# A change to a kernel

A Trainium2 kernel in raw Bass. Each change is traced through the code before it is run; then its result is given, and at the end why.

## The inputs

From the reference program:

~~~python
kernel_name = 'mk_gps_d1_gnn_r32_7830a0'
~~~

The reference program's inputs, by name, type and shape:

~~~text
x: float32 [3125, 256]
src: int32 [53125]
dst: int32 [53125]
edge_type_64: int32 [53125]
L0_gnn_query_emb: float32 [256]
L0_gnn_Wq: float32 [256, 256]
L0_gnn_bq: float32 [256]
L0_gnn_Wk: float32 [256, 256]
L0_gnn_bk: float32 [256]
L0_gnn_Wv: float32 [256, 256]
L0_gnn_bv: float32 [256]
L0_gnn_rel_w: float32 [64, 64]
L0_gnn_Wo: float32 [256, 256]
L0_gnn_bo: float32 [256]
L0_gnn_gamma: float32 [256]
L0_gnn_beta: float32 [256]
L0_mix_Wq: float32 [256, 256]
L0_mix_Wkv: float32 [512, 256]
L0_mix_Wproj: float32 [256, 256]
L0_mix_bproj: float32 [256]
L0_ffn_gate_w: float32 [256, 8]
L0_ffn_gate_b: float32 [8]
L0_ffn_W1: float32 [8, 256, 512]
L0_ffn_b1: float32 [8, 512]
L0_ffn_W2: float32 [8, 512, 256]
L0_ffn_b2: float32 [8, 256]
~~~

## The kernel

This version passes the check below. Parts that the changes do not touch are left out, as marked.

~~~python
from contextlib import ExitStack
import concourse.bass as bass
from concourse import mybir
F32 = mybir.dt.float32
BF16 = mybir.dt.bfloat16
I32 = mybir.dt.int32
ALU = mybir.AluOpType
ACT = mybir.ActivationFunctionType
AX = mybir.AxisListType
P = 128
N = 3125
C = 256
NT = (N + P - 1) // P
E_REAL = 53125
ET = (E_REAL + P - 1) // P
H, D = 4, 64
NREL = 64
MD = 32
NS = ET + NT - 1
SC = 4
SP_ = NS // SC
G = 4
NG = NS // G
UN = 10
RG = 5
# ... lines 26 to 32 stand in the diff
        self.eng, self.sem, self.base, self.n, self.per = eng, sem, base, 0, per
    def __call__(self, ins):
        ins.then_inc(self.sem, 1)
        self.n += 1
        self.eng.wait_ge(self.sem, self.base + self.n)
    def close(self):
        assert self.per is None or self.n == self.per, (self.n, self.per)
def wait(eng, sem, count):
    if isinstance(count, int) and count <= 0:
        return
    eng.wait_ge(sem, count)
# ... lines 44 to 46 left out
def load_values(nc, engine, ap, high):
    return nc.values_load_multi_w_load_instructions(ap, engines=(engine,), min_val=0, max_val=high,
                                                    skip_runtime_bounds_check_because="the step list holds node blocks only")[1]
def phase_project(nc, sem, T, d):
    s_ld, s_x, s_id, s_one, s_v, s_sq, s_a, s_p = (sem("pj_" + n) for n in
        ("loads", "x", "iota", "constants", "vector", "variance", "deviation", "pool"))
    s_xn, s_t, s_tc, s_mm, s_r, s_e, s_vb, s_k, s_qf, s_q3, s_kvb, s_ctx = (sem("pj_" + n) for n in
# ... lines 54 to 56 left out
    X, W, WQM, rstd, nmr = T["X"], T["W"], T["WQM"], T["rstd"], T["nmr"]
# ... lines 58 to 60 left out
    with nc.Block() as block:
        @block.sync
        def _(sp):
# ... lines 64 to 81 left out
        def _(pool):
# ... lines 83 to 98 left out
        def _(v):
# ... lines 100 to 103 left out
            q(v.tensor_copy(T["iota_f"][:, :], T["iota_i"][:, :]))
            q(v.tensor_copy(T["iota_p"][:, :], T["iota_pi"][:, :]))
            q(v.tensor_copy(T["mask"][:, :], T["node_i"][:, :]))
            q(v.tensor_scalar(T["mask"][:, :], T["mask"][:, :], float(N), None, ALU.is_lt))
            v.tensor_scalar(T["ident"][:, :], T["iota_f"][:, :], T["iota_p"][:, 0:1], None, ALU.is_equal).then_inc(s_one, 1)
# ... lines 109 to 125 left out
            q(v.tensor_copy(T["bias"][:, 0:512], ps_n[:, 0, 0, :]))
            q(v.tensor_copy(T["bias"][:, 512:768], ps_n[:, 0, 1, 0:256]))
            q(v.tensor_scalar(T["bias"][:, 0:C], T["bias"][:, 0:C], 0.125, None, ALU.mult))
# ... lines 129 to 133 left out
                q(v.tensor_copy(vb[:, h, :, P:P + 1], T["onesr"][:, 0:2].unsqueeze(2)))
# ... lines 135 to 144 left out
                v.tensor_tensor(kvb[:, h, 0:C], ps_n[:, h, 0, C:2 * C], T["bias"][:, C:2 * C], ALU.add).then_inc(s_kvb, 1)
                v.wait_ge(s_e, i + 1)
                v.tensor_tensor(kvb[:, h, C:2 * C], ps_n[:, h, 1, 0:C], T["bias"][:, 2 * C:3 * C], ALU.add).then_inc(s_kvb, 1)
                v.scalar_tensor_tensor(out=T["QT"][:, :, i * P:(i + 1) * P], in0=ps_n[:, h, 2, C:2 * C].rearrange("p (a c) -> p a c", a=2),
                                       scalar=0.0, in1=ex[:, h, C:2 * C].rearrange("p (a c) -> p a c", a=2), op0=ALU.max, op1=ALU.add).then_inc(s_v, 1)
# ... lines 150 to 163 left out
        def _(a):
# ... lines 165 to 186 left out
        def _(pe):
# ... lines 188 to 197 left out
            def turn(i, h):
                pe.wait_ge(s_xn, i + 1)
                wait(pe, s_tc, i)
                pe.transpose(ps_t[:, 0, :], xnb[:, i % 3, 0:P], T["ident"][:, :])
                pe.transpose(ps_t[:, 1, :], xnb[:, i % 3, P:C], T["ident"][:, :]).then_inc(s_t, 1)
# ... lines 203 to 232 left out
def phase_steps(nc, sem, T, d):
    s_ld, s_v, s_io, s_pe, s_cp, s_g, s_st, s_rdy, s_tr, s_ev = (sem("st_" + n) for n in
        ("loads", "vector", "iota", "products", "copied", "gathered", "stored", "ready", "transposed", "evac"))
    EI, rows, DL = T["EI"], T["rows"], T["DL"]
    with nc.Block() as block:
        @block.sync
        def _(sp):
            sp.dma_start(T["last_i"][0:1, :], d["edges"][:, P - 1:P].rearrange("t a -> a t"), allow_slow_non_contiguous=True).then_inc(s_ld, 16)
            sp.wait_ge(s_rdy, 2)
            for c in range(SC):
                sp.dma_start(d["dl_rows"][c * SP_:(c + 1) * SP_, :], rows[0:SP_, 0, c, :]).then_inc(s_st, 16)
                sp.dma_start(d["ty_rows"][c * SP_:(c + 1) * SP_, :], rows[0:SP_, 1, c, :]).then_inc(s_st, 16)
            sp.wait_ge(s_st, 2 * SC * 16)
        @block.gpsimd
        def _(pool):
            pool.iota(T["t_i"][0:1, :], [[1, ET]], base=0, channel_multiplier=0).then_inc(s_io, 1)
            pool.iota(T["s_i"][:, :], [[SP_, SC]], base=0, channel_multiplier=1).then_inc(s_io, 1)
            pool.wait_ge(s_cp, 1)
            for c in range(SC):
                pool.indirect_dma_start(EI[0:SP_, c, :], None, d["edges"], bass.IndirectOffsetOnAxis(ap=T["tI"][0:SP_, c:c + 1], axis=0)).then_inc(s_g, 16)
        @block.vector
        def _(v):
# ... lines 255 to 296 left out
        def _(pe):
            pe.wait_ge(s_rdy, 1)
            pe.matmul(T["ps_a"][:, 0:ET], T["onesr"][0:1, :], T["st"][0:1, :], start=True, stop=True).then_inc(s_pe, 1)
            pe.wait_ge(s_v, 12)
            for c in range(SC):
                m = pe.transpose(T["ps_a"][0:1, c * SP_:(c + 1) * SP_], T["bS"][0:SP_, c:c + 1], T["ident"][0:SP_, 0:SP_])
            m.then_inc(s_pe, 1)
            pe.wait_ge(s_rdy, 2)
            for c in range(SC):
                pe.transpose(T["ps_a"][:, c * SP_:(c + 1) * SP_], T["srow"][0:SP_, c, :], T["ident"][0:SP_, 0:SP_])
                m = pe.transpose(T["ps_b"][:, c * SP_:(c + 1) * SP_], DL[0:SP_, c, :], T["ident"][0:SP_, 0:SP_])
            m.then_inc(s_pe, 1)
# ... lines 309 to 319 left out
def gather_rows(pool, table, ixs, rows, s_ix, s_g):
    def group(j, u):
        pool.wait_ge(s_ix, UN * j + u + 1)
        pool.nop(nofuse=True)
        for k in range(G):
            c0 = ((u % RG) * G + k) * C
# ... lines 326 to 330 left out
def phase_scores(nc, sem, T, d):
    s_bc = [sem(f"sc_rows{h}") for h in range(2)]
    s_g = [[sem(f"sc_gathered{h}{k}") for k in range(G)] for h in range(RG)]
    s_ix, s_oh, s_q, s_ku, s_pr, s_done, s_ld, s_rel = (sem("sc_" + n) for n in
        ("indices", "onehots", "products", "modified", "multiplied", "reduced", "loads", "relations"))
    with nc.Block() as block:
        @block.sync
        def _(sp):
            sp.dma_start(T["rel"][:, :], d["g_rel_w"]).then_inc(s_ld, 16)
            def group(j, u):
                g, h = UN * j + u, u % 2
                wait(sp, s_oh, 2 * g - 2)
                sp.dma_start(T["dlb"][:, h, :], d["dl_rows"][bass.ds(g * G, G), :].rearrange("s e -> (s e)").unsqueeze(0).broadcast_to([P, G * P])).then_inc(s_bc[h], 16)
                sp.dma_start(T["tyb"][:, h, :], d["ty_rows"][bass.ds(g * G, G), :].rearrange("s e -> (s e)").unsqueeze(0).broadcast_to([NREL, G * P])).then_inc(s_bc[h], 16)
            each_group(sp, group)
        @block.scalar
        def _(a):
            each_group(a, lambda j, u: feed_group(a, T, T["ixs"], s_ix, s_ku, UN * j + u, u))
        @block.gpsimd
        def _(pool):
            gather_rows(pool, d["ktab"], T["ixs"], T["KG"], s_ix, s_g)
        @block.tensor
        def _(pe):
            pe.wait_ge(s_rel, 6)
            def group(j, u):
# ... lines 356 to 358 left out
                at = load_values(nc, mybir.EngineType.PE, T["qRow"][0:1, bass.ds(g * G, G)], (NT - 1) * 3 * C)
# ... lines 360 to 369 left out
        def _(v):
# ... lines 371 to 378 left out
            def onehots(j, u):
# ... lines 380 to 425 left out
def phase_softmax_weights(nc, sem, T, d):
    s_v, s_pe, s_in, s_lr, s_e, s_c, s_x, s_ev = (sem("sm_" + n) for n in
# ... lines 428 to 431 left out
    def flat(t):
# ... lines 433 to 435 left out
    with nc.Block() as block:
        @block.tensor
        def _(pe):
# ... lines 439 to 458 left out
        def _(a):
            a.wait_ge(s_in, 1)
            a.activation(ST[0:R, :, :], ST[0:R, :, :], ACT.Exp).then_inc(s_x, 1)
        @block.vector
        def _(v):
# ... lines 464 to 497 left out
def phase_aggregate(nc, sem, T, d):
    s_g = [[sem(f"ag_gathered{h}{k}") for k in range(G)] for h in range(RG)]
    s_ix, s_oh, s_w, s_wc, s_o, s_acc = (sem("ag_" + n) for n in ("indices", "onehots", "weighted", "weights", "products", "added"))
    A = C + H
    WV = T["WV"]
    with nc.Block() as block:
        @block.scalar
        def _(a):
            def group(j, u):
                g, h = UN * j + u, u % 2
                feed_group(a, T, T["ixv"], s_ix, s_w, g, u)
                wait(a, s_o, (g - 1) * G)
                a.copy(WV[:, h, :, C:A], T["S"][:, bass.ds(g * G * H, G * H)].rearrange("p (k h) -> p k h", h=H)).then_inc(s_wc, 1)
            each_group(a, group)
        @block.gpsimd
        def _(pool):
            gather_rows(pool, d["vtab"], T["ixv"], T["VG"], s_ix, s_g)
        @block.tensor
        def _(pe):
            def group(j, u):
                g, h = UN * j + u, u % 2
                pe.wait_ge(s_oh, (g + 1) * G)
                pe.wait_ge(s_w, g + 1)
                pe.wait_ge(s_wc, g + 1)
                wait(pe, s_acc, (g - 1) * G + 1)
                for k in range(G):
                    pe.matmul(T["ps_o"][:, h * G + k, 0:A], T["PM"][:, h, k, :], WV[:, h, k, :], start=True, stop=True).then_inc(s_o, 1)
            each_group(pe, group)
        @block.vector
        def _(v):
            v.memset(T["ACC"][:, :], 0.0).then_inc(s_acc, 1)
            def weigh(j, u):
                g, h = UN * j + u, u % 2
                wait(v, s_o, (g - 1) * G)
                for k in range(G):
                    v.tensor_scalar(T["PM"][:, h, k, :], T["iota_f"][:, :], T["DC"][:, bass.ds(g * G + k, 1)], None, ALU.is_equal).then_inc(s_oh, 1)
                for k in range(G):
                    v.wait_ge(s_g[u % RG][k], landed(j, u))
                v.tensor_tensor(WV[:, h, :, 0:C].rearrange("p k (x d) -> p k x d", d=D),
                                T["VG"][:, (u % RG) * G * C:(u % RG + 1) * G * C].rearrange("p (k x d) -> p k x d", d=D, x=H),
                                T["S"][:, bass.ds(g * G * H, G * H)].rearrange("p (k x) -> p k x", x=H).unsqueeze(3).broadcast_to([P, G, H, D]), ALU.mult).then_inc(s_w, 1)
            def add(j, u):
                g, h = UN * j + u, u % 2
                at = load_values(nc, mybir.EngineType.DVE, T["aRow"][0:1, bass.ds(g * G, G)], (NT - 1) * A)
                for k in range(G):
                    v.wait_ge(s_o, g * G + k + 1)
                    v.wait_ge(s_acc, g * G + k + 1)
                    acc = T["ACC"][:, bass.ds(at[k], A)]
                    v.tensor_tensor(acc, acc, T["ps_o"][:, h * G + k, 0:A], ALU.add).then_inc(s_acc, 1)
            weigh(0, 0)
            for u in range(1, UN):
                weigh(0, u)
                add(0, u - 1)
            with v.Fori(1, NG // UN, 1) as j:
                weigh(j, 0)
                add(j - 1, UN - 1)
                for u in range(1, UN):
                    weigh(j, u)
# ... lines 556 to 565 stand in the diff
    X, rstd, nmr, QT, ACC, Y, VB = (T[n] for n in ("X", "rstd", "nmr", "QT", "ACC", "Y", "VB"))
    ps_t2, ps_y, mT = T["ps_t2"], T["ps_y"], T["mT"]
    CH = [(n0, min(512, NT * P - n0)) for n0 in range(0, NT * P, 512)]
    acc3 = ACC[:, :].rearrange("p (t a) -> p t a", a=A)
    def chunk(t, c):
        return t[:, c * CT_:(c + 1) * CT_, :]
    def over_chunk(row):
        return row.unsqueeze(1).broadcast_to([P, CT_, C])
    with nc.Block() as block:
        @block.sync
        def _(sp):
            sp.dma_start(T["WP"][:, :, :], d["m_WprojT"].rearrange("(k p) n -> p k n", p=P)).then_inc(s_ld, 16)
            for c in range(NC_):
                sp.dma_start(chunk(VB, c), d["vtab"][c * CT_ * P:(c + 1) * CT_ * P, :].rearrange("(t p) c -> p t c", p=P)).then_inc(s_vt, 16)
            for n in ("gamma", "beta"):
                sp.dma_start(T[n][:, :], d["g_" + n].rearrange("(a n) -> a n", a=1).broadcast_to([P, C])).then_inc(s_ld, 16)
            for j, n in enumerate(("g_bo", "m_bproj")):
                sp.dma_start(T["bias2"][:, j, :], d[n].rearrange("(a n) -> a n", a=1).broadcast_to([P, C])).then_inc(s_ld, 16)
# ... lines 584 to 589 stand in the diff
            pool.iota(T["rank_i"][:, :], [[-1, NEXP]], base=NEXP, channel_multiplier=0).then_inc(s_i, 1)
            pool.iota(T["bd_e"][:, :], [[1, P]], base=0, channel_multiplier=0).then_inc(s_i, 1)
            pool.wait_ge(s_ld, 16 * 8)
            pool.tensor_tensor(T["bias2"][:, 1, :], T["bias2"][:, 1, :], T["beta"][:, :], ALU.add).then_inc(s_i, 1)
            pool.wait_ge(s_i, 4)
            for c in range(NC_):
                pool.wait_ge(s_xn, (c + 1) * CT_)
                pool.tensor_tensor(chunk(Y, c), chunk(Y, c), over_chunk(T["bias2"][:, 0, :]), ALU.add).then_inc(s_pb, 1)
                pool.tensor_tensor(chunk(X, c), chunk(X, c), over_chunk(T["bias2"][:, 1, :]), ALU.add).then_inc(s_pb, 1)
            for c in range(NC_):
                pool.wait_ge(s_yn, (c + 1) * CT_)
                pool.tensor_tensor(chunk(Y, c), chunk(Y, c), over_chunk(T["gamma"][:, :]), ALU.mult).then_inc(s_yg, 1)
        @block.vector
        def _(v):
            q = Seq(v, s_v)
            v.wait_ge(s_i, 3)
            q(v.tensor_copy(T["rank"][:, :], T["rank_i"][:, :]))
# ... lines 607 to 609 left out
            for a in range(2):
                q(v.tensor_scalar(T["KS"][:, a, :], T["BD"][:, :], T["CTX"][:, a, P:P + 1], None, ALU.mult))
                v.tensor_tensor(T["CB"][:, a, :], T["CTX"][:, a, 0:P], T["BD"][:, :], ALU.mult).then_inc(s_c, 1)
# ... lines 613 to 615 left out
            v.tensor_copy(T["M"][:, :, :], T["ps_s2"][:, :].rearrange("p (a c) -> p a c", a=2)).then_inc(s_m, 1)
# ... lines 617 to 626 left out
            def messages(c):
# ... lines 628 to 650 left out
            def inverse_deviation(k):
# ... lines 652 to 660 left out
                v.tensor_scalar(nmr[:, :], nmr[:, :], -1.0, None, ALU.mult).then_inc(s_sq, 1)
            inverse_deviation(1)
            v.wait_ge(s_q, NT)
            for c in range(NC_):
                v.wait_ge(s_yg, c + 1)
                q(v.tensor_tensor(chunk(X, c), chunk(X, c), chunk(Y, c), ALU.add))
                for t in range(c * CT_, (c + 1) * CT_):
                    v.bn_stats(T["stats2"][:, t, :], X[:, t, :]).then_inc(s_v, 1)
                q.n += CT_
            inverse_deviation(2)
            v.wait_ge(s_sq, 4)
            for i in range(NT):
                v.tensor_scalar(Y[:, i, :], X[:, i, :], rstd[:, i:i + 1], nmr[:, i:i + 1], ALU.mult, ALU.add).then_inc(s_xf, 1)
            v.wait_ge(s_gl, NT)
            LG, mx, eq = T["LG"], T["mx"], T["eq"]
            b3 = lambda t: t[:, :].unsqueeze(2).broadcast_to([P, NT, NEXP])
            q(v.tensor_tensor(LG[:, :, :], T["ps_s2"][:, 0:NT * NEXP].rearrange("p (t e) -> p t e", e=NEXP),
                              T["gb"][:, :].unsqueeze(1).broadcast_to([P, NT, NEXP]), ALU.add))
            q(v.tensor_reduce(mx[:, :], LG[:, :, :], AX.X, ALU.max))
            v.tensor_tensor(LG[:, :, :], LG[:, :, :], b3(mx), ALU.subtract).then_inc(s_sq, 1)
            v.wait_ge(s_a, 3)
# ... lines 682 to 697 stand in the diff
            for i in range(NT):
                a.activation(Y[:, i, :], X[:, i, :], ACT.Identity, scale=rstd[:, i:i + 1], bias=nmr[:, i:i + 1]).then_inc(s_xn, 1)
            for i in range(NT):
                a.wait_ge(s_t, i + 1)
                wait(a, s_y, i - 1)
                a.copy(mT[:, i % 2, :, :], ps_t2[:, i % 2, 0:C].rearrange("p (k n) -> p k n", k=2)).then_inc(s_tc, 1)
            a.wait_ge(s_sq, 1)
            a.activation(rstd[:, :], rstd[:, :], ACT.Sqrt).then_inc(s_a, 1)
            a.wait_ge(s_sq, 2)
            for i in range(NT):
                a.activation(Y[:, i, :], Y[:, i, :], ACT.Identity, scale=rstd[:, i:i + 1], bias=nmr[:, i:i + 1]).then_inc(s_yn, 1)
            a.wait_ge(s_sq, 3)
# ... lines 710 to 716 stand in the diff
        def _(pe):
            pe.wait_ge(s_c, 2)
            for a in range(2):
                m = pe.transpose(T["ps_s2"][:, a * P:(a + 1) * P], T["CB"][:, a, :], T["ident"][:, :])
            m.then_inc(s_pe, 1)
            pe.wait_ge(s_ld, 16 * 8)
            pe.wait_ge(s_ct, 1)
            for a in range(2):
                m = pe.matmul(T["ps_s2"][:, a * C:(a + 1) * C], T["CT"][:, a, :], T["WP"][:, a, :], start=True, stop=True)
            m.then_inc(s_pe, 1)
            for j, (a, n0, w) in enumerate([(a, n0, w) for a in range(2) for n0, w in CH]):
                wait(pe, s_ra, j - 1)
                pe.matmul(T["ps_d"][:, j % 2, 0:w], T["KS"][:, a, :], QT[:, a, n0:n0 + w], start=True, stop=True).then_inc(s_nd, 1)
            pe.wait_ge(s_m, 1)
            pe.wait_ge(s_ra, 2 * len(CH))
            def turn(n, rows):
                for k in range(2):
                    m = pe.transpose(ps_t2[:, n % 2, k * P:(k + 1) * P], rows[:, k * P:(k + 1) * P], T["ident"][:, :])
                m.then_inc(s_t, 1)
            def turn_messages(i):
                pe.wait_ge(s_ms, i // CT_ + 1)
                wait(pe, s_tc, i - 1)
                turn(i, acc3[:, i, 0:C])
            turn_messages(0)
            for i in range(NT):
                if i + 1 < NT:
                    turn_messages(i + 1)
                pe.wait_ge(s_tc, i + 1)
                wait(pe, s_q, i - 2)
# ... lines 746 to 748 left out
                    m = pe.matmul(ps_y[:, i % 3, C:2 * C], QT[:, k, i * P:(i + 1) * P], T["M"][:, k, :], start=(k == 0), stop=(k == 1))
                m.then_inc(s_y, 1)
            def turn_normed(i):
                pe.wait_ge(s_xf, i + 1)
                pe.wait_ge(s_tc, NT + i - 1)
                turn(i, Y[:, i, :])
            turn_normed(0)
            for i in range(NT):
                if i + 1 < NT:
# ... lines 758 to 856 stand in the diff
    d["ktab"] = nc.dram_tensor("ktab", (NT * P, C), F32).ap()
# ... lines 858 to 863 stand in the diff
        T = {}
        def sbuf(stack, spec):
            for n, (shape, dt) in spec.items():
                T[n] = stack.enter_context(nc.sbuf_tensor(n, list(shape), dt))
# ... lines 868 to 877 stand in the diff
                sbuf(ph, {"W": ((P, 2, 5 * C), F32), "WQM": ((P, 2, C), F32), "brow": ((1, 3 * C), F32), "qe": ((P, 2), F32),
                          "qbc": ((P, 2, P), F32), "bias": ((P, 3 * C), F32), "stats": ((P, NT, 6), F32), "qf": ((P, 2, C), F32), "mv": ((P, NT, 2), F32),
                          "xnb": ((P, 3, C), F32), "xnT": ((P, 2, 2, P), F32), "kvb": ((P, 2, 2 * C), F32),
                          "ex": ((P, 2, 2 * C), F32), "kb": ((P, 2, C), F32), "vb": ((P, 2, 2, P + 1), F32), "mask": ((P, NT), F32),
                          "iota_i": ((P, P), I32), "iota_pi": ((P, 1), I32), "node_i": ((P, NT), I32)})
                psum(ph, {"ps_n": ((P, 2, 3, 512), F32), "ps_t": ((P, 2, P), F32), "ps_c": ((P, 2, P + 1), F32)})
                phase_project(nc, sem, T, d)
            sbuf(gnn, {"SRC": ((P, NS), I32), "DC": ((P, NS), F32), "qRow": ((1, NS), I32), "aRow": ((1, NS), I32), "penf": ((P, SC, P), F32),
                       "penb": ((P, SC, P), F32), "valid": ((P, SC, P), F32), "S": ((P, NS * H), F32)})
            with ExitStack() as ph:
# ... lines 888 to 892 left out
                phase_steps(nc, sem, T, d)
            with ExitStack() as ph:
# ... lines 895 to 899 left out
                phase_scores(nc, sem, T, d)
            with ExitStack() as ph:
# ... lines 902 to 905 left out
                phase_softmax_weights(nc, sem, T, d)
            with ExitStack() as ph:
                sbuf(ph, {"VG": ((P, RG * G * C), F32), "WV": ((P, 2, G, C + H), F32), "PM": ((P, 2, G, P), F32), "ixv": ((P, RG, G), I32)})
                psum(ph, {"ps_o": ((P, 2 * G, 512), F32)})
                phase_aggregate(nc, sem, T, d)
            if dbg == "S":
                s_o = sem("s_o")
                with nc.Block() as block:
                    @block.sync
                    def _(sp):
                        sp.dma_start(d["out_S"], T["S"][:, :]).then_inc(s_o, 16)
# ... lines 917 to 923 stand in the diff
                      "bd_o": ((P, P), I32), "bd_e": ((P, P), I32), "BD": ((P, P), F32), "KS": ((P, 2, P), F32),
# ... lines 925 to 939 stand in the diff
    import numpy as np
    g = {k: np.ascontiguousarray(v) for k, v in inputs.items()}
    a = {}
    a["x"] = np.concatenate([g["x"], np.zeros((NT * P - N, C), np.float32)])
    npad = ET * P - E_REAL
    pad = np.full((npad,), PADDST, np.int32)
    dst = np.concatenate([np.full((1,), -1, np.int32), g["dst"], pad, pad[:1]])
    z = np.zeros((npad,), np.int32)
# ... lines 948 to 970 left out
~~~

## The check

Each version is built for the chip and then run in the instruction-level simulator with its race detector on. The run must end, and the outputs must be finite and agree with the reference within bounds. A version can fail by a data race, a semaphore race, a deadlock, NaN or inf, wrong values, a read of memory that it has not written, or a refusal by the build. The simulator fills memory that was never written with NaN and refuses most reads of bytes that still belong to an earlier tile.

## Change 1, to the kernel above

~~~diff
--- before.py
+++ after.py
@@ -26,7 +26,14 @@
 BIG = 1.0e30
 EPS = 1.0e-5
 NEXP, HID = 8, 512
+HC = HID // P
+W1C = 2 * HID + HC
+SLOTS = 256
+NTILE = (2 * N + NEXP * (SLOTS - 1)) // SLOTS
+UE = 4
+NSLOT = NTILE * SLOTS
 PADDST = 4095
+assert NTILE % UE == 0 and N % P != 0
 assert SC * SP_ == NS and NG * G == NS and NG % UN == 0 and UN % RG == 0 and UN % 2 == 0
 class Seq:
     def __init__(self, eng, sem, base=0, per=None):
@@ -556,10 +563,10 @@
                     add(j, u - 1)
             add(NG // UN - 1, UN - 1)
 def phase_combine(nc, sem, T, d):
-    s_ld, s_vt, s_i, s_v, s_c, s_pe, s_ct, s_m, s_a, s_t, s_tc, s_y, s_q, s_sq, s_xf, s_nd, s_ra, s_gl, s_ms, s_xn, s_pb, s_yn, s_yg = (sem("cb_" + n) for n in
+    s_ld, s_vt, s_i, s_v, s_c, s_pe, s_ct, s_m, s_a, s_t, s_tc, s_y, s_q, s_sq, s_xf, s_nd, s_ra, s_gl, s_ms, s_xn, s_pb, s_yn, s_yg, s_xt = (sem("cb_" + n) for n in
         ("loads", "v_rows", "iota", "vector", "context", "context_turned", "context_copied", "mix_matrix", "scalar",
          "turned", "turned_copied", "rows", "mixed", "variance", "normed", "denominators", "reciprocals", "logits",
-         "messages", "first_normed", "biases_added", "second_normed", "scaled"))
+         "messages", "first_normed", "biases_added", "second_normed", "scaled", "rows_stored"))
     A = C + H
     CT_ = 5
     NC_ = NT // CT_
@@ -584,6 +591,10 @@
             sp.dma_start(T["Wo"][:, :, :], d["g_Wo"].rearrange("(k p) n -> p k n", p=P)).then_inc(s_ld, 16)
             sp.dma_start(T["GW"][:, :, :], d["f_gate_w"].rearrange("(k p) n -> p k n", p=P)).then_inc(s_ld, 16)
             sp.dma_start(T["gb"][:, :], d["f_gate_b"].rearrange("(a n) -> a n", a=1).broadcast_to([P, NEXP])).then_inc(s_ld, 16)
+            for c in range(NC_):
+                sp.wait_ge(s_xf, (c + 1) * CT_)
+                sp.dma_start(d["xtab"][c * CT_ * P:(c + 1) * CT_ * P, :].rearrange("(t p) c -> p t c", p=P), chunk(Y, c)).then_inc(s_xt, 16)
+            sp.wait_ge(s_xt, 16 * NC_)
         @block.gpsimd
         def _(pool):
             pool.iota(T["bd_o"][:, :], [[0, P]], base=0, channel_multiplier=1).then_inc(s_i, 1)
@@ -682,16 +693,14 @@
             q(v.tensor_reduce(mx[:, :], LG[:, :, :], AX.X, ALU.add))
             q(v.reciprocal(mx[:, :], mx[:, :]))
             q(v.tensor_tensor(LG[:, :, :], LG[:, :, :], b3(mx), ALU.mult))
-            q(v.memset(T["CW"][:, :, :], 0.0))
             for r in range(2):
-                q(v.tensor_reduce(mx[:, :], LG[:, :, :], AX.X, ALU.max))
-                q(v.tensor_tensor(eq[:, :, :], LG[:, :, :], b3(mx), ALU.is_equal))
+                top, sel = T["PV"][:, r, :], T["SEL"][:, r, :, :]
+                q(v.tensor_reduce(top, LG[:, :, :], AX.X, ALU.max))
+                q(v.tensor_tensor(eq[:, :, :], LG[:, :, :], top.unsqueeze(2).broadcast_to([P, NT, NEXP]), ALU.is_equal))
                 q(v.tensor_tensor(eq[:, :, :], eq[:, :, :], T["rank"][:, :].unsqueeze(1).broadcast_to([P, NT, NEXP]), ALU.mult))
-                q(v.tensor_reduce(T["fr"][:, :], eq[:, :, :], AX.X, ALU.max))
-                q(v.tensor_tensor(eq[:, :, :], T["rank"][:, :].unsqueeze(1).broadcast_to([P, NT, NEXP]), b3(T["fr"]), ALU.is_equal))
-                q(v.tensor_tensor(T["sel"][:, :, :], eq[:, :, :], LG[:, :, :], ALU.mult))
-                q(v.tensor_tensor(T["CW"][:, :, :], T["CW"][:, :, :], T["sel"][:, :, :], ALU.add))
-                q(v.tensor_scalar(eq[:, :, :], eq[:, :, :], -2.0, None, ALU.mult))
+                q(v.tensor_reduce(mx[:, :], eq[:, :, :], AX.X, ALU.max))
+                q(v.tensor_tensor(sel, T["rank"][:, :].unsqueeze(1).broadcast_to([P, NT, NEXP]), b3(mx), ALU.is_equal))
+                q(v.tensor_scalar(eq[:, :, :], sel, -2.0, None, ALU.mult))
                 q(v.tensor_tensor(LG[:, :, :], LG[:, :, :], eq[:, :, :], ALU.add))
         @block.scalar
         def _(a):
@@ -710,7 +719,8 @@
             a.activation(rstd[:, :], rstd[:, :], ACT.Sqrt).then_inc(s_a, 1)
             for i in range(NT):
                 a.wait_ge(s_t, NT + i + 1)
-                a.copy(T["XF"][:, :, i * P:(i + 1) * P], ps_t2[:, i % 2, 0:C].rearrange("p (k n) -> p k n", k=2)).then_inc(s_tc, 1)
+                wait(a, s_gl, i - 1)
+                a.copy(mT[:, i % 2, :, :], ps_t2[:, i % 2, 0:C].rearrange("p (k n) -> p k n", k=2)).then_inc(s_tc, 1)
             a.wait_ge(s_sq, 5)
             a.activation(T["LG"][:, :, :], T["LG"][:, :, :], ACT.Exp).then_inc(s_a, 1)
         @block.tensor
@@ -758,99 +768,256 @@
                     turn_normed(i + 1)
                 pe.wait_ge(s_tc, NT + i + 1)
                 for k in range(2):
-                    m = pe.matmul(T["ps_s2"][:, i * NEXP:(i + 1) * NEXP], T["XF"][:, k, i * P:(i + 1) * P], T["GW"][:, k, :],
+                    m = pe.matmul(T["ps_s2"][:, i * NEXP:(i + 1) * NEXP], mT[:, i % 2, k, :], T["GW"][:, k, :],
                                   start=(k == 0), stop=(k == 1))
                 m.then_inc(s_gl, 1)
-def phase_experts(nc, sem, T, d):
-    s_w = [sem(f"ex_weights{h}") for h in range(2)]
-    s_b, s_h, s_hg, s_y, s_acc, s_ct, s_cc, s_o = (sem("ex_" + n) for n in
-        ("b2", "hidden", "activated", "rows", "added", "weights_turned", "weights_copied", "stored"))
-    TC = 5
-    NCH, CW_ = NT // TC, TC * P
-    HC = HID // P
-    X, XF = T["X"], T["XF"]
+def phase_route(nc, sem, T, d):
+    s_ld, s_i, s_v, s_m, s_pe, s_oh, s_mm, s_inv = (sem("rt_" + n) for n in
+        ("loads", "iota", "vector", "chosen", "counts", "onehots", "placed", "slots"))
+    s_w = sem("rt_weights")
+    SEL, M, TE, INC, posf = (T[n] for n in ("SEL", "Msel", "TE", "INC", "posf"))
+    NA = 2 * NT
+    NB = NSLOT // P
+    ps_m, ps_inv = T["ps_m"], T["ps_inv"]
     with nc.Block() as block:
         @block.sync
         def _(sp):
-            sp.dma_start(T["b2"][:, :], d["f_b2"]).then_inc(s_b, 16)
             for e in range(NEXP):
-                if e >= 2:
-                    sp.wait_ge(s_acc, NT + (e - 1) * NT)
-                sp.dma_start(T["W1"][:, e % 2, :, :], d["f_W1"][e].rearrange("(k p) n -> p k n", p=P)).then_inc(s_w[e % 2], 16)
-                sp.dma_start(T["W2"][:, e % 2, :, :], d["f_W2"][e].rearrange("(k p) n -> p k n", p=P)).then_inc(s_w[e % 2], 16)
-                sp.dma_start(T["b1"][:, e % 2, :], d["f_b1"][e].rearrange("(k p) -> p k", p=P), allow_slow_non_contiguous=True).then_inc(s_w[e % 2], 16)
-            sp.wait_ge(s_acc, NT * (NEXP + 1))
-            for t in range(NT):
-                r = min(P, N - t * P)
-                sp.dma_start(d["out"][t * P:t * P + r, :], X[0:r, t, :]).then_inc(s_o, 16)
-            sp.wait_ge(s_o, 16 * NT)
+                w1 = T["W1"][:, e * W1C:(e + 1) * W1C]
+                sp.dma_start(w1[:, 0:2 * HID].rearrange("p (k n) -> p k n", k=2), d["f_W1"][e].rearrange("(k p) n -> p k n", p=P)).then_inc(s_w, 16)
+                sp.dma_start(w1[:, 2 * HID:W1C], d["f_b1"][e].rearrange("(k p) -> p k", p=P), allow_slow_non_contiguous=True).then_inc(s_w, 16)
+                sp.dma_start(T["W2"][:, e * HC * C:(e + 1) * HC * C].rearrange("p (k n) -> p k n", k=HC),
+                             d["f_W2"][e].rearrange("(k p) n -> p k n", p=P)).then_inc(s_w, 16)
+                sp.dma_start(T["B2"][:, e * C:(e + 1) * C], d["f_b2"][e:e + 1, :].broadcast_to([P, C])).then_inc(s_w, 16)
+            sp.wait_ge(s_w, 64 * NEXP)
+        @block.gpsimd
+        def _(pool):
+            pool.iota(T["as_i"][:, :], [[P, NA]], base=1, channel_multiplier=1).then_inc(s_i, 1)
+            pool.iota(T["sl_i"][:, :], [[P, NB]], base=0, channel_multiplier=1).then_inc(s_i, 1)
+            pool.iota(T["tl_i"][:, :], [[1, NTILE]], base=0, channel_multiplier=0).then_inc(s_i, 1)
+        @block.vector
+        def _(v):
+            q = Seq(v, s_v)
+            v.wait_ge(s_i, 3)
+            q(v.tensor_copy(T["asg"][:, :], T["as_i"][:, :]))
+            q(v.tensor_copy(T["slot"][:, :], T["sl_i"][:, :]))
+            q(v.tensor_copy(T["tl"][:, :], T["tl_i"][:, :]))
+            q(v.tensor_scalar(T["LT"][:, :], T["iota_f"][:, :], T["iota_p"][:, 0:1], None, ALU.is_gt))
+            q(v.tensor_scalar(T["real"][:, :], T["asg"][:, 0:NT], float(N), None, ALU.is_le))
+            q(v.tensor_tensor(M[:, :, :], SEL[:, 0, :, :], SEL[:, 1, :, :], ALU.add))
+            v.tensor_tensor(M[:, :, :], M[:, :, :], T["real"][:, :].unsqueeze(2).broadcast_to([P, NT, NEXP]), ALU.mult).then_inc(s_m, 1)
+            q(v.memset(T["keep"][:, :, :], 1.0))
+            q(v.memset(T["keep"][:, :, 0:1], 0.0))
+            v.wait_ge(s_pe, 1)
+            q(v.tensor_copy(TE[:, :, :], ps_m[:, 1, 0:NT * NEXP].rearrange("p (t e) -> p e t", e=NEXP)))
+            q(v.tensor_tensor_scan(INC[:, :, :].rearrange("p e t -> p (e t)"), T["keep"][:, :, :].rearrange("p e t -> p (e t)"),
+                                   TE[:, :, :].rearrange("p e t -> p (e t)"), 0.0, ALU.mult, ALU.add))
+            q(v.tensor_scalar(T["cnt_e"][:, :], INC[:, :, NT - 1], float(SLOTS - 1), None, ALU.add))
+            q(v.tensor_copy(T["cnt_i"][:, :], T["cnt_e"][:, :]))
+            q(v.tensor_scalar(T["cnt_i"][:, :], T["cnt_i"][:, :], SLOTS.bit_length() - 1, None, ALU.logical_shift_right))
+            q(v.tensor_copy(T["cnt_e"][:, :], T["cnt_i"][:, :]))
+            q(v.tensor_tensor_scan(T["base"][:, :], T["onesr"][:, 0:NEXP], T["cnt_e"][:, :], 0.0, ALU.mult, ALU.add))
+            q(v.tensor_tensor(T["base"][:, :], T["base"][:, :], T["cnt_e"][:, :], ALU.subtract))
+            q(v.tensor_tensor(T["ge"][:, :, :], T["tl"][:, :].unsqueeze(2).broadcast_to([P, NTILE, NEXP]),
+                              T["base"][:, :].unsqueeze(1).broadcast_to([P, NTILE, NEXP]), ALU.is_ge))
+            q(v.tensor_reduce(T["ex_t"][:, :], T["ge"][:, :, :], AX.X, ALU.add))
+            for n, width in enumerate((W1C, HC * C, C)):
+                q(v.tensor_scalar(T["tl"][:, :], T["ex_t"][:, :], -1.0, float(width), ALU.add, ALU.mult))
+                q(v.tensor_copy(T["off"][:, n, :], T["tl"][:, :]))
+            q(v.tensor_scalar(T["base"][:, :], T["base"][:, :], float(SLOTS), None, ALU.mult))
+            q(v.tensor_tensor(INC[:, :, :], INC[:, :, :], TE[:, :, :], ALU.subtract))
+            q(v.tensor_tensor(INC[:, :, :], INC[:, :, :], T["base"][:, :].unsqueeze(2).broadcast_to([P, NEXP, NT]), ALU.add))
+            q(v.tensor_tensor(M[:, :, :], ps_m[:, 0, 0:NT * NEXP].rearrange("p (t e) -> p t e", e=NEXP),
+                              INC[:, :, :].rearrange("p e t -> p t e"), ALU.add))
+            q(v.tensor_scalar(T["real"][:, :], T["real"][:, :], -1.0, -float(NSLOT), ALU.add, ALU.mult))
+            for r in range(2):
+                q(v.tensor_tensor(SEL[:, r, :, :], SEL[:, r, :, :], M[:, :, :], ALU.mult))
+                q(v.tensor_reduce(posf[:, r * NT:(r + 1) * NT], SEL[:, r, :, :], AX.X, ALU.add))
+                q(v.tensor_tensor(posf[:, r * NT:(r + 1) * NT], posf[:, r * NT:(r + 1) * NT], T["real"][:, :], ALU.add))
+            q(v.tensor_copy(T["pos_i"][:, :], posf[:, :]))
+            q(v.tensor_scalar(T["pos_h"][:, :], T["pos_i"][:, :], P.bit_length() - 1, None, ALU.logical_shift_right))
+            q(v.tensor_scalar(T["pos_i"][:, :], T["pos_i"][:, :], P - 1, None, ALU.bitwise_and))
+            q(v.tensor_copy(T["hi_f"][:, :], T["pos_h"][:, :]))
+            q(v.tensor_copy(T["lo_f"][:, :], T["pos_i"][:, :]))
+            for a in range(NA):
+                wait(v, s_mm, a - 3)
+                v.tensor_scalar(T["OHh"][:, a % 4, :], T["iota_f"][:, 0:NB], T["hi_f"][:, a:a + 1], None, ALU.is_equal).then_inc(s_oh, 1)
+                v.tensor_scalar(T["OHl"][:, a % 4, :], T["iota_f"][:, :], T["lo_f"][:, a:a + 1], T["asg"][:, a:a + 1], ALU.is_equal,
+                                ALU.mult).then_inc(s_oh, 1)
+            v.wait_ge(s_mm, NA)
+            v.tensor_copy(T["inv"][0:NB, :], ps_inv[0:NB, 0:P]).then_inc(s_inv, 1)
+            v.wait_ge(s_mm, NA + 1)
+            vv, t1 = T["vv"][:, :], T["t1"][:, :]
+            q(v.tensor_copy(vv, ps_inv[:, 128:128 + NB]))
+            q(v.tensor_scalar(t1, vv, 0.0, None, ALU.is_equal))
+            q(v.tensor_scalar(T["slot"][:, :], T["slot"][:, :], float(NA * P + 1), None, ALU.add))
+            q(v.tensor_tensor(t1, t1, T["slot"][:, :], ALU.mult))
+            q(v.tensor_tensor(t1, t1, vv, ALU.add))
+            q(v.tensor_scalar(t1, t1, -1.0, None, ALU.add))
+            q(v.tensor_copy(T["DI"][:, :], t1))
+            q(v.tensor_scalar(t1, vv, float(NT * P), -float(NT * P), ALU.is_gt, ALU.mult))
+            q(v.tensor_tensor(vv, vv, t1, ALU.add))
+            q(v.tensor_scalar(vv, vv, -1.0, 0.0, ALU.add, ALU.max))
+            q(v.tensor_copy(T["GI"][:, :], vv))
         @block.tensor
         def _(pe):
-            pe.wait_ge(s_b, 16)
-            for t in range(NT):
-                if t:
-                    pe.wait_ge(s_cc, t)
-                pe.transpose(T["ps_w"][0:NEXP, 0:P], T["CW"][:, t, :], T["ident"][:, :]).then_inc(s_ct, 1)
-                pe.wait_ge(s_cc, t + 1)
-                if t:
-                    pe.wait_ge(s_acc, t)
-                pe.matmul(T["ps_o2"][:, 0, 0:C], T["cT"][0:NEXP, :], T["b2"][:, :], start=True, stop=True).then_inc(s_y, 1)
-            for e in range(NEXP):
-                pe.wait_ge(s_w[e % 2], 48 * (e // 2 + 1))
-                def chunk(j):
-                    g = e * NCH + j
-                    for m in range(HC):
-                        if e > 0 or not isinstance(j, int):
-                            pe.wait_ge(s_hg, (g - 1) * HC + m + 1)
-                        for w in range(2):
-                            for k in range(2):
-                                r = pe.matmul(T["ps_h"][:, m % 2, w, 0:CW_ // 2], T["W1"][:, e % 2, k, m * P:(m + 1) * P],
-                                              XF[:, k, bass.ds(j * CW_ + w * CW_ // 2, CW_ // 2)], start=(k == 0), stop=(k == 1))
-                        r.then_inc(s_h, 1)
-                        if m < HC - 1 and m >= 1:
-                            pe.wait_ge(s_hg, g * HC + m)
-                    pe.wait_ge(s_hg, (g + 1) * HC)
-                    for t in range(TC):
-                        n = g * TC + t
-                        pe.wait_ge(s_acc, (n - 1 if t else n) + NT)
-                        for m in range(HC):
-                            r = pe.matmul(T["ps_o2"][:, t % 2, 0:C],
-                                          T["HT"][:, m, t * P:(t + 1) * P], T["W2"][:, e % 2, m, :], start=(m == 0), stop=(m == HC - 1))
-                        r.then_inc(s_y, 1)
-                chunk(0)
-                with pe.Fori(1, NCH, 1) as j:
-                    chunk(j)
+            pe.wait_ge(s_m, 1)
+            flat = M[:, :, :].rearrange("p t e -> p (t e)")
+            pe.matmul(ps_m[:, 0, 0:NT * NEXP], T["LT"][:, :], flat, start=True, stop=True)
+            pe.matmul(ps_m[:, 1, 0:NT * NEXP], T["onesr"][:, :], flat, start=True, stop=True).then_inc(s_pe, 1)
+            for a in range(NA):
+                pe.wait_ge(s_oh, 2 * a + 2)
+                pe.matmul(ps_inv[0:NB, 0:P], T["OHh"][:, a % 4, :], T["OHl"][:, a % 4, :], start=(a == 0), stop=(a == NA - 1)).then_inc(s_mm, 1)
+            pe.wait_ge(s_inv, 1)
+            pe.transpose(ps_inv[:, 128:128 + NB], T["inv"][0:NB, :], T["ident"][0:NB, 0:NB]).then_inc(s_mm, 1)
+def phase_experts(nc, sem, T, d):
+    s_gx = [sem(f"ex_gathered{u}") for u in range(UE)]
+    s_sc = [sem(f"ex_scattered{u}") for u in range(UE)]
+    s_gi, s_di, s_t, s_xt, s_wc, s_h, s_hg, s_y, s_ye = (sem("ex_" + n) for n in
+        ("gather_indices", "scatter_indices", "turned", "turned_copied", "weights_copied", "hidden", "activated", "rows", "rows_copied"))
+    NI = NTILE // UE
+    HB = SLOTS // P
+    XG, XT, WB, HT, YG = (T[n] for n in ("XG", "XT", "WB", "HT", "YG"))
+    def offset(engine, n, g, high):
+        return load_values(nc, engine, T["off"][0:1, n, bass.ds(g, 1)], high)[0]
+    def each_group_of_tiles(eng, body):
+        for u in range(UE):
+            body(0, u, True)
+        with eng.Fori(1, NI - 1, 1) as j:
+            for u in range(UE):
+                body(j, u, True)
+        for u in range(UE):
+            body(NI - 1, u, False)
+    with nc.Block() as block:
+        @block.gpsimd
+        def _(pool):
+            def gather(j, u):
+                pool.wait_ge(s_gi, UE * j + u + 1)
+                pool.nop(nofuse=True)
+                for w in range(HB):
+                    pool.indirect_dma_start(XG[:, (u * HB + w) * C:(u * HB + w + 1) * C], None, d["xtab"],
+                                            bass.IndirectOffsetOnAxis(ap=T["GX"][:, u, w:w + 1], axis=0)).then_inc(s_gx[u], 16)
+            def scatter(j, u, more):
+                pool.wait_ge(s_di, UE * j + u + 1)
+                pool.wait_ge(s_ye, (UE * j + u + 1) * HB)
+                pool.nop(nofuse=True)
+                for w in range(HB):
+                    pool.indirect_dma_start(d["ytab"], bass.IndirectOffsetOnAxis(ap=T["DX"][:, u, w:w + 1], axis=0),
+                                            YG[:, (u * HB + w) * C:(u * HB + w + 1) * C], None).then_inc(s_sc[u], 16)
+                if more:
+                    gather(j + 1, u)
+            for u in range(UE):
+                gather(0, u)
+            each_group_of_tiles(pool, scatter)
+            for u in range(UE):
+                pool.wait_ge(s_sc[u], 16 * HB * NI)
         @block.scalar
         def _(a):
-            for t in range(NT):
-                a.wait_ge(s_ct, t + 1)
-                a.copy(T["cT"][0:NEXP, :], T["ps_w"][0:NEXP, 0:P]).then_inc(s_cc, 1)
-            for e in range(NEXP):
-                a.wait_ge(s_w[e % 2], 48 * (e // 2 + 1))
-                def chunk(j):
-                    g = e * NCH + j
-                    a.wait_ge(s_y, g * TC + NT)
+            def gather_indices(j, u):
+                g = UE * j + u
+                wait(a, s_t, g - UE + 1)
+                a.copy(T["GX"][:, u, :], T["GI"][:, bass.ds(g * HB, HB)]).then_inc(s_gi, 1)
+            def weights(j, u):
+                g = UE * j + u
+                at = offset(mybir.EngineType.Activation, 0, g, (NEXP - 1) * W1C)
+                wait(a, s_hg, (g - 1) * HC)
+                a.copy(WB[:, u % 2, :], T["W1"][:, bass.ds(at, W1C)]).then_inc(s_wc, 1)
+            def tile(j, u, more):
+                g = UE * j + u
+                if more or u + 1 < UE:
+                    weights(j + (u + 1) // UE, (u + 1) % UE)
+                wait(a, s_sc[u], j * 16 * HB)
+                a.copy(T["DX"][:, u, :], T["DI"][:, bass.ds(g * HB, HB)]).then_inc(s_di, 1)
+                for m in range(HC):
+                    a.wait_ge(s_h, g * HC + m + 1)
+                    if m == 0:
+                        wait(a, s_y, (g - 1) * HB)
+                    a.activation(HT[:, u % 2, m, :], T["ps_h"][:, m % 2, 0:SLOTS], ACT.Gelu, bias=WB[:, u % 2, 2 * HID + m:2 * HID + m + 1]).then_inc(s_hg, 1)
+                if more:
+                    gather_indices(j + 1, u)
+            for u in range(UE):
+                gather_indices(0, u)
+            weights(0, 0)
+            each_group_of_tiles(a, tile)
+        @block.tensor
+        def _(pe):
+            def turn(j, u):
+                g = UE * j + u
+                pe.wait_ge(s_gx[u], (j + 1) * 16 * HB)
+                wait(pe, s_xt, g - 1)
+                for w in range(HB):
+                    for k in range(2):
+                        c0 = (u * HB + w) * C + k * P
+                        m = pe.transpose(T["ps_x"][:, u % 2, k * SLOTS + w * P:k * SLOTS + (w + 1) * P], XG[:, c0:c0 + P], T["ident"][:, :])
+                m.then_inc(s_t, 1)
+            def tile(j, u, more):
+                g = UE * j + u
+                at = offset(mybir.EngineType.PE, 1, g, (NEXP - 1) * HC * C)
+                pe.wait_ge(s_xt, g + 1)
+                pe.wait_ge(s_wc, g + 1)
+                for m in range(HC):
+                    wait(pe, s_hg, g * HC + m - 1)
+                    for k in range(2):
+                        r = pe.matmul(T["ps_h"][:, m % 2, 0:SLOTS], WB[:, u % 2, k * HID + m * P:k * HID + (m + 1) * P], XT[:, u % 2, k, :],
+                                      start=(k == 0), stop=(k == 1))
+                    r.then_inc(s_h, 1)
+                if more or u + 1 < UE:
+                    turn(j + (u + 1) // UE, (u + 1) % UE)
+                pe.wait_ge(s_hg, (g + 1) * HC)
+                for w in range(HB):
+                    wait(pe, s_ye, (g - 1) * HB + w + 1)
                     for m in range(HC):
-                        a.wait_ge(s_h, g * HC + m + 1)
-                        a.activation(T["HT"][:, m, :].rearrange("p (w n) -> p w n", w=2), T["ps_h"][:, m % 2, :, 0:CW_ // 2], ACT.Gelu,
-                                     bias=T["b1"][:, e % 2, m:m + 1]).then_inc(s_hg, 1)
-                chunk(0)
-                with a.Fori(1, NCH, 1) as j:
-                    chunk(j)
+                        r = pe.matmul(T["ps_y2"][:, w, 0:C], HT[:, u % 2, m, w * P:(w + 1) * P], T["W2"][:, bass.ds(at + m * C, C)],
+                                      start=(m == 0), stop=(m == HC - 1))
+                    r.then_inc(s_y, 1)
+            turn(0, 0)
+            each_group_of_tiles(pe, tile)
         @block.vector
         def _(v):
-            for t in range(NT):
-                v.wait_ge(s_y, t + 1)
-                v.tensor_tensor(X[:, t, :], X[:, t, :], T["ps_o2"][:, 0, 0:C], ALU.add).then_inc(s_acc, 1)
-            for e in range(NEXP):
-                with v.Fori(0, NCH, 1) as j:
-                    for t in range(TC):
-                        n = (e * NCH + j) * TC + t
-                        v.wait_ge(s_y, n + 1 + NT)
-                        v.wait_ge(s_acc, n + NT)
-                        x = X[:, bass.ds(j * TC + t, 1), :].rearrange("p a c -> p (a c)")
-                        v.scalar_tensor_tensor(out=x, in0=T["ps_o2"][:, t % 2, 0:C], scalar=T["CW"][:, bass.ds(j * TC + t, 1), e:e + 1].rearrange("p a b -> p (a b)"),
-                                               in1=x, op0=ALU.mult, op1=ALU.add).then_inc(s_acc, 1)
+            def turned(j, u):
+                g = UE * j + u
+                v.wait_ge(s_t, g + 1)
+                wait(v, s_h, (g - 1) * HC)
+                v.tensor_copy(XT[:, u % 2, :, :], T["ps_x"][:, u % 2, :].rearrange("p (k n) -> p k n", k=2)).then_inc(s_xt, 1)
+            def tile(j, u, more):
+                g = UE * j + u
+                if more or u + 1 < UE:
+                    turned(j + (u + 1) // UE, (u + 1) % UE)
+                at = offset(mybir.EngineType.DVE, 2, g, (NEXP - 1) * C)
+                wait(v, s_sc[u], j * 16 * HB)
+                for w in range(HB):
+                    v.wait_ge(s_y, g * HB + w + 1)
+                    v.tensor_tensor(YG[:, (u * HB + w) * C:(u * HB + w + 1) * C], T["ps_y2"][:, w, 0:C], T["B2"][:, bass.ds(at, C)], ALU.add).then_inc(s_ye, 1)
+            turned(0, 0)
+            each_group_of_tiles(v, tile)
+def phase_finish(nc, sem, T, d):
+    s_y = [sem(f"fi_rows{c}") for c in range(5)]
+    s_a, s_o = sem("fi_added"), sem("fi_stored")
+    X, YF = T["X"], T["YF"]
+    CT_ = NT // 5
+    with nc.Block() as block:
+        @block.sync
+        def _(sp):
+            for c in range(5):
+                for r in range(2):
+                    r0 = (r * NT + c * CT_) * P
+                    sp.dma_start(YF[:, r, c * CT_:(c + 1) * CT_, :], d["ytab"][r0:r0 + CT_ * P, :].rearrange("(t p) c -> p t c", p=P)).then_inc(s_y[c], 16)
+            for c in range(5):
+                sp.wait_ge(s_a, (c + 1) * CT_ * 2)
+                full = min(CT_, N // P - c * CT_)
+                sp.dma_start(d["out"][c * CT_ * P:(c * CT_ + full) * P, :].rearrange("(t p) c -> p t c", p=P), X[:, c * CT_:c * CT_ + full, :]).then_inc(s_o, 16)
+            sp.dma_start(d["out"][(NT - 1) * P:N, :], X[0:N - (NT - 1) * P, NT - 1, :]).then_inc(s_o, 16)
+            sp.wait_ge(s_o, 16 * 6)
+        @block.vector
+        def _(v):
+            for c in range(5):
+                v.wait_ge(s_y[c], 32)
+                for r in range(2):
+                    for t in range(c * CT_, (c + 1) * CT_):
+                        if r:
+                            v.wait_ge(s_a, c * CT_ * 2 + t - c * CT_ + 1)
+                        v.scalar_tensor_tensor(out=X[:, t, :], in0=YF[:, r, t, :], scalar=T["PV"][:, r, t:t + 1], in1=X[:, t, :],
+                                               op0=ALU.mult, op1=ALU.add).then_inc(s_a, 1)
 DRAM_IN = ["x", "edges", "g_query", "g_Wq", "g_bq", "g_Wk", "g_bk", "g_Wv", "g_bv", "g_rel_w", "g_Wo", "g_bo", "g_gamma",
            "g_beta", "m_WqT", "m_WkvT", "m_WprojT", "m_bproj", "f_gate_w", "f_gate_b", "f_W1", "f_b1", "f_W2", "f_b2"]
 def build(nc, d, dbg=None):
@@ -858,6 +1025,8 @@
     d["vtab"] = nc.dram_tensor("vtab", (NT * P, C), F32).ap()
     d["dl_rows"] = nc.dram_tensor("dl_rows", (NS, P), BF16).ap()
     d["ty_rows"] = nc.dram_tensor("ty_rows", (NS, P), BF16).ap()
+    d["xtab"] = nc.dram_tensor("xtab", (NT * P, C), F32).ap()
+    d["ytab"] = nc.dram_tensor("ytab", (2 * NT * P + NSLOT, C), F32).ap()
     with ExitStack() as ctx:
         def sem(name):
             return ctx.enter_context(nc.semaphore(name))
@@ -868,10 +1037,12 @@
         def psum(stack, spec):
             for n, (shape, dt) in spec.items():
                 T[n] = stack.enter_context(nc.psum_tensor(n, list(shape), dt))
-        sbuf(ctx, {"X": ((P, NT, C), F32), "rstd": ((P, NT), F32), "nmr": ((P, NT), F32), "QT": ((P, 2, NT * P), F32),
+        sbuf(ctx, {"X": ((P, NT, C), F32), "rstd": ((P, NT), F32), "nmr": ((P, NT), F32),
+                   "SEL": ((P, 2, NT, NEXP), F32), "PV": ((P, 2, NT), F32),
                    "CTX": ((P, 2, P + 1), F32), "iota_f": ((P, P), F32), "iota_p": ((P, 1), F32), "ident": ((P, P), F32),
                    "onesr": ((P, P), F32), "zero": ((P, P + 1), F32)})
-        sbuf(ctx, {"CW": ((P, NT, NEXP), F32), "ACC": ((P, NT * (C + H)), F32)})
+        mid = ctx.enter_context(ExitStack())
+        sbuf(mid, {"QT": ((P, 2, NT * P), F32), "ACC": ((P, NT * (C + H)), F32)})
         with ExitStack() as gnn:
             sbuf(gnn, {"Q3": ((P, NT * 3 * C), BF16)})
             with ExitStack() as ph:
@@ -917,7 +1088,6 @@
                         sp.dma_start(d["out_A"], T["ACC"][:, :]).then_inc(s_o, 16)
                         sp.wait_ge(s_o, 32)
                 return
-        sbuf(ctx, {"XF": ((P, 2, NT * P), F32)})
         with ExitStack() as ph:
             sbuf(ph, {"Y": ((P, NT, C), F32), "VB": ((P, NT, C), F32), "Wo": ((P, 2, C), F32), "WP": ((P, 2, C), F32), "GW": ((P, 2, NEXP), F32),
                       "bias2": ((P, 2, C), F32), "gb": ((P, NEXP), F32), "gamma": ((P, C), F32), "beta": ((P, C), F32),
@@ -925,15 +1095,33 @@
                       "CB": ((P, 2, P), F32), "CT": ((P, 2, P), F32), "M": ((P, 2, C), F32), "dv": ((P, 512), F32),
                       "iz": ((P, NT, H), F32), "dn": ((P, NT, H), F32), "stats2": ((P, NT, 6), F32),
                       "mv2": ((P, NT, 2), F32), "mT": ((P, 2, 2, P), F32), "LG": ((P, NT, NEXP), F32),
-                      "mx": ((P, NT), F32), "fr": ((P, NT), F32), "eq": ((P, NT, NEXP), F32), "sel": ((P, NT, NEXP), F32),
+                      "mx": ((P, NT), F32), "eq": ((P, NT, NEXP), F32),
                       "rank": ((P, NEXP), F32), "rank_i": ((P, NEXP), I32)})
             psum(ph, {"ps_s2": ((P, 2 * C), F32), "ps_d": ((P, 2, 512), F32), "ps_t2": ((P, 2, 512), F32), "ps_y": ((P, 3, 2 * C), F32)})
             phase_combine(nc, sem, T, d)
+        mid.close()
+        with ExitStack() as ffn:
+            NB, HB = NSLOT // P, SLOTS // P
+            sbuf(ffn, {"W1": ((P, NEXP * W1C), F32), "W2": ((P, NEXP * HC * C), F32), "B2": ((P, NEXP * C), F32),
+                       "GI": ((P, NB), I32), "DI": ((P, NB), I32), "off": ((P, 3, NTILE), I32)})
+            with ExitStack() as ph:
+                sbuf(ph, {"Msel": ((P, NT, NEXP), F32), "TE": ((P, NEXP, NT), F32), "INC": ((P, NEXP, NT), F32), "keep": ((P, NEXP, NT), F32),
+                          "posf": ((P, 2 * NT), F32), "as_i": ((P, 2 * NT), I32), "sl_i": ((P, NB), I32), "tl_i": ((P, NTILE), I32),
+                          "asg": ((P, 2 * NT), F32), "slot": ((P, NB), F32), "tl": ((P, NTILE), F32), "LT": ((P, P), F32),
+                          "real": ((P, NT), F32), "cnt_e": ((P, NEXP), F32), "cnt_i": ((P, NEXP), I32), "base": ((P, NEXP), F32),
+                          "ge": ((P, NTILE, NEXP), F32), "ex_t": ((P, NTILE), F32), "pos_i": ((P, 2 * NT), I32),
+                          "pos_h": ((P, 2 * NT), I32), "hi_f": ((P, 2 * NT), F32), "lo_f": ((P, 2 * NT), F32),
+                          "OHh": ((P, 4, NB), F32), "OHl": ((P, 4, P), F32), "inv": ((NB, P), F32), "vv": ((P, NB), F32), "t1": ((P, NB), F32)})
+                psum(ph, {"ps_m": ((P, 2, 512), F32), "ps_inv": ((P, 512), F32)})
+                phase_route(nc, sem, T, d)
+            with ExitStack() as ph:
+                sbuf(ph, {"XG": ((P, UE * SLOTS * C // P), F32), "YG": ((P, UE * SLOTS * C // P), F32), "GX": ((P, UE, HB), I32),
+                          "DX": ((P, UE, HB), I32), "WB": ((P, 2, W1C), F32), "XT": ((P, 2, 2, SLOTS), F32), "HT": ((P, 2, HC, SLOTS), F32)})
+                psum(ph, {"ps_h": ((P, 2, 512), F32), "ps_x": ((P, 2, 512), F32), "ps_y2": ((P, 2, 512), F32)})
+                phase_experts(nc, sem, T, d)
         with ExitStack() as ph:
-            sbuf(ph, {"W1": ((P, 2, 2, HID), F32), "W2": ((P, 2, HID // P, C), F32), "b1": ((P, 2, HID // P), F32),
-                      "b2": ((NEXP, C), F32), "cT": ((NEXP, P), F32), "HT": ((P, HID // P, 5 * P), F32)})
-            psum(ph, {"ps_w": ((P, P), F32), "ps_o2": ((P, 2, 512), F32), "ps_h": ((P, 2, 2, 512), F32)})
-            phase_experts(nc, sem, T, d)
+            sbuf(ph, {"YF": ((P, 2, NT, C), F32)})
+            phase_finish(nc, sem, T, d)
 DBG=None
 OUTS={"out":(N,C)}
 def lay_out(inputs):
~~~

### Trace

1. Hunks in order.
- Constants: HC=4, W1C=1028, SLOTS=256, NTILE=(6250+2040)//256=32, UE=4, NSLOT=8192; 32%4=0 and 3125%128=53, so the assert holds.
- `phase_combine`: new `s_xt`; Y is stored to DRAM `xtab` in 5 chunks.
- Top-2 selection writes `PV` and `SEL`; `CW`, `fr`, `sel` go.
- The second turn loop copies into `mT[:, i % 2]` in place of `XF`, with a wait on `s_gl`; gate matmuls read `mT`.
- New `phase_route` (`ps_m`, `ps_inv`, weights, `GI`, `DI`, `off`), new `phase_experts` (gather, two matmul layers, scatter to `ytab`), new `phase_finish`.
- Allocation: `QT`, `ACC` move to `mid`, closed after combine; `SEL`, `PV` long-lived.

2. `xtab` store. `sp.wait_ge(s_xf, (c + 1) * CT_)` gives 5..25, matching the 25 `then_inc(s_xf, 1)` writes of Y. No printed line writes Y afterwards. `sp.wait_ge(s_xt, 16 * NC_)`=80 completes the stores inside the block.

3. `mT` reuse. Copy i overwrites the slot read by gate matmul i-2; `wait(a, s_gl, i - 1)` covers it. For i=0,1 the earlier readers are first-loop matmuls; `a.wait_ge(s_t, NT + i + 1)` is raised by a later PE transpose, and the Trainium skill, "TensorE: Matmul & The Clock Gate", states matmuls end in program order. `pe.wait_ge(s_tc, NT + i + 1)` orders the read.

4. `SEL`, `PV`: every write goes through `q`, which waits on its own increment. Both r are written before the block ends.

5. SBUF in route, per partition. `ffn`: W1 32896, W2 32768, B2 8192, GI/DI/off under 1 KiB. X is 25600; the rest is small, and QT and ACC (51600) are freed. Experts adds XG 8192, YG 8192, WB 8224, XT 4096, HT 8192. YF is 51200 after `ffn` closes. All far below 208 KiB. `mid` was opened after the ctx tensors and the later ctx allocation of `XF` is removed, so closing follows stack order. PSUM: route 3 banks, experts 6.

6. Route semaphores. `s_w`: 4 DMAs × 8 × 16 = 512 = `64 * NEXP`. `s_m` guards M for PE; M is rewritten only after `v.wait_ge(s_pe, 1)`, raised by the second of two ordered matmuls. Does the unwaited `M *= real` race the later vector write of M? The chain `s_m` → PE → `s_pe` orders it. `OHh` slot a%4: `wait(v, s_mm, a - 3)` means matmul a-4 is finished; PE waits `s_oh` ≥ 2a+2. `ps_inv` is one bank: the copy waits `s_mm` ≥ 50, the transpose waits `s_inv`, the next read waits `s_mm` ≥ 51. The transpose writes columns 128:192 after the group is read, so its bit clear is harmless.

7. Route values. `asg` = 1+128a+p; `real` = node ≤ 3124. `LT[p,f]` = f>p gives the count of earlier partitions; ones gives tile totals. `base` is an exclusive sum of tile counts; `ex_t`-1 is the last expert with base ≤ tile, which skips empty experts, range 0..7. Padded nodes get +8192, so hi ≥ 64 and no one-hot hits `iota_f[:, 0:64]`. `vv[p,b]` is slot 128b+p. `DI` for an empty slot is slot+6400, at most 14591 < 14592 rows. `GI` is vv-1 or vv-3201, clamped at 0. Indices are unique and in range. `iota_p` and `onesr` live in ctx and were written in project.

8. Who writes the `ytab` rows read in finish? A filled slot scatters to row `asg`-1 = r·3200+node, with node ≤ 3124 only. Rows 3125..3199 and 6325..6399 belong to padded nodes, which step 7 shows have no slot; empty slots go to rows ≥ 6400. No other printed line writes `ytab`. In finish, c=4: r=0 has r0=20·128=2560, rows 2560..3199; r=1 has r0=45·128=5760, rows 5760..6399. So 75 unwritten rows per r are loaded into `YF[53:128, r, 24, :]`. They hold NaN, and `scalar_tensor_tensor(out=X[:, t, :], in0=YF[:, r, t, :], ...)` at t=24 over all 128 partitions turns `X[53:128, 24, :]` into NaN. The last store is `X[0:N - (NT - 1) * P, NT - 1, :]`, rows 0:53; c=4 has full=min(5,4)=4. The NaN stays per partition and misses `out`, but the unwritten read occurs on every schedule.

9. Experts, gather side. `GX[:, u]` rewrite for g+4 waits `s_t` ≥ g+1, which follows `s_gx[u]` ≥ (j+1)·32, the finished gather; XG reads are done too, and pool waits `s_gi`. Each `s_gx[u]` wait is the full count, and the next gather on u needs that turn done. `DX` and `YG` rewrites wait `s_sc[u]` ≥ 32j. In the loop, j=1 waits are positive: `(g-1)*HC`=12, `g-UE+1`≥5.

10. Experts, PSUM and double buffers. `ps_x` slot: `wait(pe, s_xt, g - 1)` covers copy g-2. `XT`: `s_h` ≥ (g-1)·4 ends tile g-2's matmuls. `WB`: `s_hg` ≥ (g-1)·4 ends the activations of g-2, each of which waited `s_h`. `ps_h[m % 2]`: `s_hg` ≥ 4g+m-1 covers activation 4g+m-2. `HT`: `s_y` ≥ (g-1)·2. `ps_y2[w]`: `s_ye` ≥ 2(g-1)+w+1 covers the previous add on that bank.

11. Deadlock? Scalar `weights(g+1)` needs its own earlier activations; `gather_indices` needs turn g, issued in PE tile g-1. Vector `turned(g+1)` needs turn g+1, issued before PE's second layer; that turn needs gather g+1, issued after scatter g-3, which needs `s_ye` of tile g-3. Every wait points backward. Final `s_sc[u]` = 16·2·8 = 256, matching 8 scatters of 2 DMAs.

12. Operand legality. The register offset sits on the moving operand `W2[:, bass.ds(...)]`, with bounds 7168+768+256=8192; the stationary weights are copied to static `WB`. Each vector op takes one PSUM input. `bias` is a static [128,1] view. Whether the builder accepts this scan form or the int shifts, the Trainium skill does not say.

13. Finish ordering. r=1 waits `s_a` ≥ 10c+(t-5c)+1, the r=0 update of the same t. Stores wait (c+1)·10; the tail store follows the wait for 50; `s_o` = 6·16. Scatter indices are unique, so no two scatters share a row.

14. Weighing. Synchronisation closes at each place; the riskiest, the `GX`/`XG` reuse, is closed by `wait(a, s_t, g - UE + 1)`. The certain finding is step 8: unwritten `ytab` rows are loaded and computed on, late in the run. A DMA moves the NaN fill unchanged; the first engine operation on it produces NaN in X at t=24. The outputs would be finite, so a pass remains possible if only `out` is inspected. The forecast is NaN on the way, with an unwritten read as the near alternative.

Verdict before the run: it produces NaN or inf (chance of passing: 36 in 100).

### Result

The version produced NaN or inf.

~~~text
NonfiniteError: ytab has 19200 nan elements, 11.71875%
~~~

## Trying a fix

Step 8 found this fault: per `r`, 75 unwritten `ytab` rows of 256 make the 19200 NaN elements, 11.71875% of one `c = 4` load of 640 rows. A repair must keep padded rows out of both load and sum; clearing `YF` afterwards would still read them.

~~~diff
--- before.py
+++ after.py
@@ -1002,5 +1002,9 @@
                 for r in range(2):
                     r0 = (r * NT + c * CT_) * P
-                    sp.dma_start(YF[:, r, c * CT_:(c + 1) * CT_, :], d["ytab"][r0:r0 + CT_ * P, :].rearrange("(t p) c -> p t c", p=P)).then_inc(s_y[c], 16)
+                    full = min(CT_, N // P - c * CT_)
+                    sp.dma_start(YF[:, r, c * CT_:c * CT_ + full, :], d["ytab"][r0:r0 + full * P, :].rearrange("(t p) c -> p t c", p=P)).then_inc(s_y[c], 16)
+            for r in range(2):
+                r0 = (r * NT + NT - 1) * P
+                sp.dma_start(YF[0:N - (NT - 1) * P, r, NT - 1, :], d["ytab"][r0:r0 + N - (NT - 1) * P, :]).then_inc(s_y[4], 16)
             for c in range(5):
                 sp.wait_ge(s_a, (c + 1) * CT_ * 2)
@@ -1012,10 +1016,11 @@
         def _(v):
             for c in range(5):
-                v.wait_ge(s_y[c], 32)
+                v.wait_ge(s_y[c], 64 if c == 4 else 32)
                 for r in range(2):
                     for t in range(c * CT_, (c + 1) * CT_):
                         if r:
                             v.wait_ge(s_a, c * CT_ * 2 + t - c * CT_ + 1)
-                        v.scalar_tensor_tensor(out=X[:, t, :], in0=YF[:, r, t, :], scalar=T["PV"][:, r, t:t + 1], in1=X[:, t, :],
+                        n = min(P, N - t * P)
+                        v.scalar_tensor_tensor(out=X[0:n, t, :], in0=YF[0:n, r, t, :], scalar=T["PV"][0:n, r, t:t + 1], in1=X[0:n, t, :],
                                                op0=ALU.mult, op1=ALU.add).then_inc(s_a, 1)
 DRAM_IN = ["x", "edges", "g_query", "g_Wq", "g_bq", "g_Wk", "g_bk", "g_Wv", "g_bv", "g_rel_w", "g_Wo", "g_bo", "g_gamma",
~~~

The loads now end at node 3124, and the sum at `t = 24` covers partitions 0:53, so neither the unwritten `ytab` rows nor the unfilled part of `YF` is read. Four loads raise `s_y[4]` to 64, the new wait; `s_a` still reaches 50 and `s_o` 96. No space is added. The run got as far as `phase_finish`, so what remains is mainly a late race there or wrong values from the routing; a pass is likely. Chance of passing: 85 in 100.

The patched version passed the check.

The run confirms that, with the padded rows kept out of load and sum, no further fault shows in the check, `out` included; the patched version was not run on a chip. The patch cures the fault: the rows are no longer read. It gives up one load per `r` for `c = 4`, split in two, and leaves `X[53:128, 24, :]` without the expert sum, which no store takes. Writing zeros to the padded rows of `ytab` before `phase_finish` loads them should also do (not run), so a repair need not keep those rows out of load and sum, as the text before the patch had it.

## Why change 1 failed

The deciding rule comes from the message: the simulator stops on NaN fill in a DMA's source, before any engine computes on it. Before the change no scatter table stood in between: the experts ran over all 25 tiles from `XF` in SBUF, padded nodes included.

Only the checker objects. On a chip (not run), stale bytes would reach partitions 53..127 of X's last tile, the update works per partition, and the tail store takes rows 0:53.

The trace in hindsight. The forecast before the run was right, and step 8 decided it.

- Step 14, "the first engine operation on it produces NaN": the message names `ytab`, so the run stopped at the DMA. This also settles "a pass remains possible if only `out` is inspected". For the same reason the run never reached the update that step 8 says turns `X[53:128, 24, :]` into NaN.
- Step 7, "Indices are unique": this holds for `DI` only. `GI` repeats, since empty slots clamp to 0 and both r give the same node.
- Step 9, "`(g-1)*HC`=12": `weights` and `turned` run one tile ahead, so the smallest value in the loop is 16, at g=5.

Step 7's write of `onesr` rested on left-out lines. Step 12's doubt is settled: the build accepted the scan and the shifts.

To carry over. When a DRAM scratch table may be filled only in part, as by an indirect scatter that skips padded nodes, list the rows that its writes can reach and compare them with every row range loaded back, especially the last partial tile.
